# Per-group adjacency tensors in DRAM and a finer pipeline for the last group's neighbor product, combine and store

A Trainium2 kernel in raw Bass, reviewed for correctness before it was run.

## The reference

~~~python
import numpy as np
import jax
import jax.numpy as jnp
def _softmax(x, axis=-1):
    return jax.nn.softmax(x, axis=axis)
def _gelu(x):
    return jax.nn.gelu(x, approximate=True)
def _silu(x):
    return jax.nn.silu(x)
def _sigmoid(x):
    return jax.nn.sigmoid(x)
def _layernorm(x, axis=-1, eps=1e-05):
    m = jnp.mean(x, axis=axis, keepdims=True)
    v = jnp.var(x, axis=axis, keepdims=True)
    return (x - m) / jnp.sqrt(v + eps)
def _scatter_add(tgt, idx, src, axis=0):
    return tgt.at[idx].add(src)
def _segment_sum(src, seg, n):
    return jax.ops.segment_sum(src, seg, n)
kernel_name = 'mk_adj_preln_d1_adj_r2_53883b'
def setup_inputs(seed: int=0):
    np.random.seed(seed)
    _w = jnp.asarray
    def _rec_inputs():
        import jax
        import jax.numpy as jnp
        _gk = jax.random.key(seed)
        x = 8.953e-05 + 1 * jax.random.normal(jax.random.fold_in(_gk, 1), (5000, 64), jnp.float32)
        _w = (1.0 + jnp.arange(5000, dtype=jnp.float32)) ** (-0.5)
        _w = _w / _w.mean()
        _pij = jnp.clip(0.0032 * _w[:, None] * _w[None, :], 0.0, 1.0)
        _a = jax.random.uniform(jax.random.fold_in(_gk, 2), (5000, 5000)) < _pij
        _a = jnp.logical_or(_a, jnp.eye(5000, dtype=bool))
        _af = _a.astype(jnp.float32)
        _af = _af * jax.random.uniform(jax.random.fold_in(_gk, 3), (5000, 5000), jnp.float32, 0.05, 1)
        adj = _af
        return (x, adj)
    x, adj = _rec_inputs()
    def _L0_gnn_setup():
        import jax, jax.numpy as jnp
        import numpy as np
        N = 5000
        F = 64
        H = 64
        EPS = 1e-07
        key = jax.random.key(seed)
        k1, k2, k3, k4, k5 = jax.random.split(key, 5)
        x = jax.random.normal(k1, (N, F), dtype=jnp.float32)
        adj_matrix = jax.random.uniform(k2, (N, N), dtype=jnp.float32)
        num_neighbors = jax.random.uniform(k3, (N,), dtype=jnp.float32)
        fc_w = jax.random.normal(k4, (H, 2 * F), dtype=jnp.float32) / np.sqrt(2 * F)
        fc_b = jax.random.normal(k5, (H,), dtype=jnp.float32) * 0.01
        return {'x': x, 'adj_matrix': adj_matrix, 'num_neighbors': num_neighbors, 'fc_w': fc_w, 'fc_b': fc_b}
    _L0_gnn_all = _L0_gnn_setup()
    _L0_gnn_in = {k: v for k, v in _L0_gnn_all.items() if k in ('num_neighbors', 'fc_w', 'fc_b')}
    del _L0_gnn_all
    return {'x': x, 'adj': adj, 'L0_gnn_num_neighbors': _L0_gnn_in['num_neighbors'], 'L0_gnn_fc_w': _L0_gnn_in['fc_w'], 'L0_gnn_fc_b': _L0_gnn_in['fc_b']}
def reference(x, adj, L0_gnn_num_neighbors, L0_gnn_fc_w, L0_gnn_fc_b):
    import jax
    import jax.numpy as jnp
    def _L0_gnn_ref(x, adj_matrix, num_neighbors, fc_w, fc_b):
        import jax, jax.numpy as jnp
        import numpy as np
        N = 5000
        F = 64
        H = 64
        EPS = 1e-07
        neighbors = adj_matrix @ x
        neighbors = neighbors / (num_neighbors[:, None] + EPS)
        self_and_neighbor = jnp.concatenate([x, neighbors], axis=-1)
        out = self_and_neighbor @ fc_w.T + fc_b
        return jax.nn.relu(out)
    h = jnp.maximum(_layernorm(x, axis=-1), 0.0)
    x = x + _L0_gnn_ref(h, adj, L0_gnn_num_neighbors, L0_gnn_fc_w, L0_gnn_fc_b)
    return x
_drawn_inputs = setup_inputs
def setup_inputs(seed=0):
    import zlib
    import numpy as np
    out = dict(_drawn_inputs(seed))
    spreads = {}
    factors = {}
    for name, (base, spread) in spreads.items():
        noise = np.random.default_rng([zlib.crc32(name.encode()), seed]).standard_normal(out[name].shape)
        drawn = base * np.exp(spread * noise) if base else spread * noise
        out[name] = jnp.asarray(drawn.astype(out[name].dtype))
    for name, factor in factors.items():
        out[name] = (out[name] * factor).astype(out[name].dtype)
    return out
~~~

## The kernel before

This version passed the check below.

~~~python
from contextlib import ExitStack
import numpy as np
import concourse.bass as bass
from concourse import mybir
ALU = mybir.AluOpType
ACT = mybir.ActivationFunctionType
F32 = mybir.dt.float32
F32R = mybir.dt.float32r
AX_X = mybir.AxisListType.X
P = 128
BANK = 512
BANK_TILES = BANK // P
RAW = 7
PLAIN = 4
SPLITS = RAW - 1
EXTRA = 3
HALVES = 3
PEEL = (10, 17, 10)
LAST = 1
ROUND = 8
LN_EPS = 1e-5
DIV_EPS = 1e-7
def gnn_layer(nc, x, adj_t, num_neighbors, fc_t, fc_b, out):
    N, F = x.shape
    CH = N // P
    REM = N - CH * P
    TILES = CH + 1
    assert 0 < REM <= 32 and TILES % ROUND == 0 and all((CH - k - LAST) % RAW == 0 for k in PEEL) and 2 * F == P
    GROUPS = [(0, 16, 0), (16, 16, 4), (32, 8, 2)]
    G = len(GROUPS)
    assert sum(g[1] for g in GROUPS) == TILES
    WIDE = GROUPS[0][1] * P
    ROUNDS = TILES // ROUND
    REM_AT = 7
    SUMS_AT = HALVES - 1
    TRANSPOSE_AT = {1: 0, 4: 1, 7: 2, 9: 3, 11: 4}
    HT_AT = {c + HALVES: r for c, r in TRANSPOSE_AT.items()}
    SELF_AT = {c + 2: r for c, r in TRANSPOSE_AT.items()}
    SELF_OUT_AT = {c + HALVES: r for c, r in SELF_AT.items()}
    NEIGHBOR_AT = [{}, {5: 0, 8: 1}, {2: 2, 5: 3}]
    FINISH_AT = [{c + HALVES: r for c, r in k.items()} for k in NEIGHBOR_AT]
    def cols(g):
        t0, tiles, _ = GROUPS[g]
        return t0 * P, min(N, (t0 + tiles) * P) - t0 * P
    def banks(g):
        w = cols(g)[1]
        return [(GROUPS[g][2] + b, b * BANK, min(BANK, w - b * BANK)) for b in range(-(-w // BANK))]
    def plain(n, s):
        return s == PLAIN or (isinstance(n, int) and n < EXTRA)
    def split_index(q, s):
        return q * SPLITS + s - (s > PLAIN) - EXTRA
    def half_slot(s):
        return (s - (s > PLAIN)) % HALVES
    def half_slot_free(n, s):
        last = [s - d for d in range(1, RAW + 1) if (s - d) % RAW != PLAIN and half_slot((s - d) % RAW) == half_slot(s)][0]
        return n + (last - s) + 1
    with ExitStack() as ctx:
        def sb(name, shape, dt=F32):
            return ctx.enter_context(nc.sbuf_tensor(name, shape, dt))
        def sem(name):
            return ctx.enter_context(nc.semaphore(name))
        raw = [sb(f"raw{s}", [P, WIDE]) for s in range(RAW)]
        hi = [sb(f"hi{s}", [P, WIDE], F32R) for s in range(HALVES)]
        lo = [sb(f"lo{s}", [P, WIDE], F32R) for s in range(HALVES)]
        adj_rem = sb("adj_rem", [REM, WIDE])
        x_sb = sb("x_sb", [P, TILES, F])
        h_sb = sb("h_sb", [P, TILES, F])
        square = sb("square", [P, TILES, F])
        self_sb = sb("self_sb", [P, TILES, F])
        h_parts = sb("h_parts", [P, TILES, 2, F], F32R)
        w_split = [sb(f"w_split{s}", [P, 2 * F], F32R) for s in range(RAW)]
        w_plain = {s: sb(f"w_plain{s}", [P, 2 * F]) for s in (*range(EXTRA), PLAIN)}
        w_rem = sb("w_rem", [REM, 2 * F])
        ht = [sb(f"ht{i}", [F + 1, ROUND * P]) for i in range(2)]
        sums = sb("sums", [P, WIDE])
        prod = sb("prod", [P, ROUND * F])
        w_self = sb("w_self", [F + 1, F])
        w_nbr = sb("w_nbr", [2 * F, F])
        nn = sb("nn", [P, TILES])
        rnn = sb("rnn", [P, TILES])
        ident = sb("ident", [P, P])
        mean = sb("mean", [P, TILES])
        var = sb("var", [P, TILES])
        std = sb("std", [P, TILES])
        rstd = sb("rstd", [P, TILES])
        psum = [ctx.enter_context(nc.psum_tensor(f"bank{b}", [P, BANK], F32)) for b in range(8)]
        T_BANKS, S_BANK, Y_BANK = (2, 3), 0, [1, 1, 0, 1, 0]
        x_cleared = sem("x_cleared")
        x_loaded = [sem("x_loaded_first"), sem("x_loaded_rest")]
        nn_cleared = sem("nn_cleared")
        nn_loaded = sem("nn_loaded")
        weights_loaded = sem("weights_loaded")
        raw_loaded = [sem(f"raw_loaded{s}") for s in range(RAW)]
        rem_loaded = sem("rem_loaded")
        ln_dve = sem("ln_dve")
        ln_act = sem("ln_act")
        ident_cleared = sem("ident_cleared")
        ident_ready = sem("ident_ready")
        ones_ready = sem("ones_ready")
        h_hi_done = sem("h_hi_done")
        h_lo_done = sem("h_lo_done")
        plain_cleared = sem("plain_cleared")
        rem_ready = sem("rem_ready")
        staged = sem("staged")
        hi_done = sem("hi_done")
        lo_done = sem("lo_done")
        pe_done = sem("pe_done")
        rem_done = sem("rem_done")
        ht_transposed = sem("ht_transposed")
        ht_copied = sem("ht_copied")
        self_summed = sem("self_summed")
        self_copied = sem("self_copied")
        sums_copied = sem("sums_copied")
        y_ready = sem("y_ready")
        combine = sem("combine")
        out_ready = sem("out_ready")
        stored = sem("stored")
        rnn_chain = sem("rnn_chain")
        table_loaded = sem("table_loaded")
        LN_OPS = 8
        PARTS = [(0, ROUND), (ROUND, TILES)]
        x_main = x[0:CH * P, :].rearrange("(p t) f -> p t f", t=CH)
        nn_main = num_neighbors[0:CH * P].rearrange("(p t) -> p t", t=CH)
        nn_rem = num_neighbors[CH * P:N].rearrange("(p t) -> p t", t=1)
        out_main = out[0:CH * P, :].rearrange("(p t) f -> p t f", t=CH)
        bias_row = fc_b.rearrange("(a f) -> a f", a=1)
        def bcast(v):
            return v.unsqueeze(2).to_broadcast([P, v.shape[1], F])
        def steps(eng, g, step, between=None):
            def written_out(c):
                n = g * CH + c
                step(c, n, n // RAW, n % RAW)
            for c in range(PEEL[g]):
                written_out(c)
                if between is not None:
                    between(c)
            with eng.Fori(0, (CH - PEEL[g] - LAST) // RAW) as it:
                for j in range(RAW):
                    c0 = PEEL[g] + j
                    n0 = g * CH + c0
                    step(it * RAW + c0, it * RAW + n0, it + n0 // RAW, n0 % RAW)
            for c in range(CH - LAST, CH):
                written_out(c)
        def started(n, back):
            return not isinstance(n, int) or n >= back
        block = ctx.enter_context(nc.Block())
        @block.sync
        def _(sp):
            def load(g):
                c0, w = cols(g)
                def step(c, n, q, s):
                    if started(n, RAW):
                        if not plain(n - RAW, s):
                            sp.wait_ge(lo_done, split_index(q - 1, s) + 1)
                        else:
                            sp.wait_ge(pe_done, n - RAW + 1)
                    k0 = c * P
                    sp.dma_start(raw[s][:, 0:w], adj_t[bass.ds(k0, P), c0:c0 + w]).then_inc(raw_loaded[s], 16)
                return step
            def load_rem(g):
                c0, w = cols(g)
                if g:
                    sp.wait_ge(rem_done, g)
                sp.dma_start(adj_rem[:, 0:w], adj_t[CH * P:N, c0:c0 + w]).then_inc(rem_loaded, 16)
            def store(t0, t1):
                n_rows = min(t1, CH) - t0
                sp.dma_start(out_main[:, t0:t0 + n_rows, :], self_sb[:, t0:t0 + n_rows, :]).then_inc(stored, 16)
            sp.dma_start(x_sb[:, 0:ROUND, :], x_main[:, 0:ROUND, :]).then_inc(x_loaded[0], 16)
            sp.dma_start(x_sb[:, ROUND:CH, :], x_main[:, ROUND:CH, :]).then_inc(x_loaded[1], 16)
            sp.wait_ge(x_cleared, 1)
            sp.dma_start(x_sb[0:REM, CH, :], x[CH * P:N, :]).then_inc(x_loaded[1], 16)
            def between(g):
                def other(c):
                    if c == REM_AT - 2:
                        load_rem(g)
                    if g == 0 and c == RAW - 1:
                        load_small()
                return other
            def load_small():
                sp.wait_ge(table_loaded, 1)
                sp.dma_start(nn[:, 0:CH], nn_main).then_inc(nn_loaded, 16)
                sp.dma_start(nn[0:REM, CH:TILES], nn_rem).then_inc(nn_loaded, 16)
                sp.dma_start(w_self[0:F, :], fc_t[0:F, :]).then_inc(weights_loaded, 16)
                sp.dma_start(w_self[F:F + 1, :], bias_row).then_inc(weights_loaded, 16)
                sp.dma_start(w_nbr[0:F, :], fc_t[F:2 * F, :]).then_inc(weights_loaded, 16)
                sp.dma_start(w_nbr[F:2 * F, :], fc_t[F:2 * F, :]).then_inc(weights_loaded, 16)
            for g in range(G):
                steps(sp, g, load(g), between(g))
                if g:
                    t0, tiles, _ = GROUPS[g - 1]
                    sp.wait_ge(out_ready, (t0 + tiles) // ROUND)
                    store(t0, t0 + tiles)
            t0, tiles, _ = GROUPS[G - 1]
            sp.wait_ge(out_ready, TILES // ROUND)
            store(t0, t0 + tiles)
            sp.dma_start(out[CH * P:N, :], self_sb[0:REM, CH, :]).then_inc(stored, 16)
            sp.wait_ge(stored, 16 * (G + 1))
        @block.gpsimd
        def _(pool):
            nc.gpsimd.memset(ident[:], 0.0).then_inc(ident_cleared, 1)
            pool.wait_ge(ident_cleared, 1)
            nc.gpsimd.affine_select(out=ident[:], in_=ident[:], compare_op=ALU.not_equal, fill=1.0, base=0,
                                    pattern=[[-1, P]], channel_multiplier=1).then_inc(ident_ready, 1)
            pool.wait_ge(plain_cleared, len(w_plain) + 1)
            pool.wait_ge(h_hi_done, 1)
            pool.wait_ge(h_lo_done, 1)
            def step(c, n, q, s):
                if started(n, RAW):
                    pool.wait_ge(pe_done, n - RAW + 1)
                if not plain(n, s):
                    nc.gpsimd.tensor_copy(w_split[s][:].rearrange("p (a b f) -> p a b f", a=1, b=2),
                                          h_parts[:, bass.ds(c, 1), :, :]).then_inc(staged, 1)
                else:
                    nc.gpsimd.tensor_copy(w_plain[s][:, 0:F].rearrange("p (a f) -> p a f", a=1),
                                          h_sb[:, bass.ds(c, 1), :]).then_inc(staged, 1)
            def rest_of_h(c):
                if c == ROUND - 1:
                    pool.wait_ge(h_hi_done, 2)
                    pool.wait_ge(h_lo_done, 2)
                    nc.gpsimd.tensor_copy(w_rem[:, 0:F], h_sb[0:REM, CH, :]).then_inc(rem_ready, 1)
            for g in range(G):
                steps(pool, g, step, rest_of_h if g == 0 else None)
        @block.scalar
        def _(act):
            act.wait_ge(nn_cleared, 1)
            nc.scalar.activation(std[:, 0:1], nn[:, 0:1], ACT.Sqrt).then_inc(table_loaded, 1)
            def high(g):
                w = cols(g)[1]
                def step(c, n, q, s):
                    if plain(n, s):
                        return
                    act.wait_ge(raw_loaded[s], 16 * q + 16)
                    free = half_slot_free(n, s)
                    if not isinstance(free, int) or free > 0:
                        act.wait_ge(pe_done, free)
                    nc.scalar.activation(hi[half_slot(s)][:, 0:w], raw[s][:, 0:w], ACT.Copy).then_inc(hi_done, 1)
                return step
            def ln_square(part):
                t0, t1 = PARTS[part]
                act.wait_ge(ln_dve, LN_OPS * part + 3)
                nc.scalar.activation(square[:, t0:t1, :], h_sb[:, t0:t1, :], ACT.Square).then_inc(ln_act, 1)
            def ln_std(part):
                t0, t1 = PARTS[part]
                act.wait_ge(ln_dve, LN_OPS * part + 5)
                nc.scalar.activation(std[:, t0:t1], var[:, t0:t1], ACT.Sqrt).then_inc(ln_act, 1)
            def split_h(part):
                t0, t1 = PARTS[part]
                act.wait_ge(ln_dve, LN_OPS * (part + 1))
                nc.scalar.activation(h_parts[:, t0:t1, 0, :], h_sb[:, t0:t1, :], ACT.Copy).then_inc(h_hi_done, 1)
            def copy_ht(r):
                for i, b in enumerate(T_BANKS):
                    act.wait_ge(ht_transposed, 2 * r + i + 1)
                    if r >= 2 and i == 0:
                        act.wait_ge(self_summed, r - 1)
                    nc.scalar.activation(ht[r % 2][0:F, i * BANK:(i + 1) * BANK], psum[b][0:F, :],
                                         ACT.Copy).then_inc(ht_copied, 1)
            def copy_sums(g):
                act.wait_ge(pe_done, CH * (g + 1))
                if g:
                    act.wait_ge(y_ready, (GROUPS[g - 1][0] + GROUPS[g - 1][1]) // ROUND)
                for b, c0, w in banks(g):
                    nc.scalar.activation(sums[:, c0:c0 + w], psum[b][:, 0:w], ACT.Copy).then_inc(sums_copied, 1)
            ln_square(0)
            ln_std(0)
            split_h(0)
            ln_square(1)
            for g in range(G):
                def between(c, g=g):
                    if g == 0 and c in (3, 5):
                        (ln_std, split_h)[c // 5](1)
                    if g and c == SUMS_AT:
                        copy_sums(g - 1)
                    if g == 1 and c in HT_AT:
                        copy_ht(HT_AT[c])
                steps(act, g, high(g), between)
            copy_sums(G - 1)
        @block.vector
        def _(dve):
            nc.vector.memset(x_sb[:, CH, :], 0.0).then_inc(x_cleared, 1)
            nc.vector.memset(nn[:], 1.0).then_inc(nn_cleared, 1)
            for i in range(2):
                nc.vector.memset(ht[i][F:F + 1, :], 1.0).then_inc(ones_ready, 1)
            for w in (*w_plain.values(), w_rem):
                nc.vector.memset(w[:], 0.0).then_inc(plain_cleared, 1)
            def low(g):
                w = cols(g)[1]
                def step(c, n, q, s):
                    if plain(n, s):
                        return
                    dve.wait_ge(hi_done, split_index(q, s) + 1)
                    i = half_slot(s)
                    nc.vector.tensor_tensor(lo[i][:, 0:w], raw[s][:, 0:w], hi[i][:, 0:w].bitcast(F32),
                                            ALU.subtract).then_inc(lo_done, 1)
                return step
            def invert_neighbors():
                dve.wait_ge(nn_loaded, 32)
                nc.vector.tensor_scalar(nn[:], nn[:], DIV_EPS, None, ALU.add).then_inc(rnn_chain, 1)
                dve.wait_ge(rnn_chain, 1)
                nc.vector.reciprocal(rnn[:], nn[:]).then_inc(rnn_chain, 1)
            def center(part):
                t0, t1 = PARTS[part]
                if part:
                    dve.wait_ge(x_loaded[1], 32)
                else:
                    dve.wait_ge(x_loaded[0], 16)
                nc.vector.tensor_reduce(mean[:, t0:t1], x_sb[:, t0:t1, :], AX_X, ALU.add).then_inc(ln_dve, 1)
                dve.wait_ge(ln_dve, LN_OPS * part + 1)
                nc.vector.tensor_scalar(mean[:, t0:t1], mean[:, t0:t1], 1.0 / F, None, ALU.mult).then_inc(ln_dve, 1)
                dve.wait_ge(ln_dve, LN_OPS * part + 2)
                nc.vector.tensor_tensor(h_sb[:, t0:t1, :], x_sb[:, t0:t1, :], bcast(mean[:, t0:t1]),
                                        ALU.subtract).then_inc(ln_dve, 1)
            def variance(part):
                t0, t1 = PARTS[part]
                dve.wait_ge(ln_act, 2 * part + 1)
                nc.vector.tensor_reduce(var[:, t0:t1], square[:, t0:t1, :], AX_X, ALU.add).then_inc(ln_dve, 1)
                dve.wait_ge(ln_dve, LN_OPS * part + 4)
                nc.vector.tensor_scalar(var[:, t0:t1], var[:, t0:t1], 1.0 / F, LN_EPS, ALU.mult,
                                        ALU.add).then_inc(ln_dve, 1)
            def normalize(part):
                t0, t1 = PARTS[part]
                dve.wait_ge(ln_act, 2 * part + 2)
                nc.vector.reciprocal(rstd[:, t0:t1], std[:, t0:t1]).then_inc(ln_dve, 1)
                dve.wait_ge(ln_dve, LN_OPS * part + 6)
                nc.vector.tensor_tensor(h_sb[:, t0:t1, :], h_sb[:, t0:t1, :], bcast(rstd[:, t0:t1]),
                                        ALU.mult).then_inc(ln_dve, 1)
                dve.wait_ge(ln_dve, LN_OPS * part + 7)
                nc.vector.tensor_scalar(h_sb[:, t0:t1, :], h_sb[:, t0:t1, :], 0.0, None, ALU.max).then_inc(ln_dve, 1)
            def low_h(part):
                t0, t1 = PARTS[part]
                dve.wait_ge(h_hi_done, part + 1)
                nc.vector.tensor_tensor(h_parts[:, t0:t1, 1, :], h_sb[:, t0:t1, :],
                                        h_parts[:, t0:t1, 0, :].bitcast(F32), ALU.subtract).then_inc(h_lo_done, 1)
            def copy_self(r):
                dve.wait_ge(self_summed, r + 1)
                nc.vector.tensor_copy(self_sb[:, r * ROUND:(r + 1) * ROUND, :],
                                      psum[S_BANK][:].rearrange("p (t f) -> p t f", f=F)).then_inc(self_copied, 1)
            def finish(r):
                t = slice(r * ROUND, (r + 1) * ROUND)
                p3 = prod[:].rearrange("p (t f) -> p t f", f=F)
                dve.wait_ge(y_ready, r + 1)
                if r == 0:
                    dve.wait_ge(rnn_chain, 2)
                nc.vector.tensor_tensor(p3, psum[Y_BANK[r]][:].rearrange("p (t f) -> p t f", f=F),
                                        bcast(rnn[:, t]), ALU.mult).then_inc(combine, 1)
                dve.wait_ge(combine, 2 * r + 1)
                dve.wait_ge(self_copied, r + 1)
                nc.vector.tensor_tensor(self_sb[:, t, :], p3, self_sb[:, t, :], ALU.add).then_inc(combine, 1)
                dve.wait_ge(combine, 2 * r + 2)
                nc.vector.scalar_tensor_tensor(self_sb[:, t, :], self_sb[:, t, :], 0.0, x_sb[:, t, :],
                                               ALU.max, ALU.add).then_inc(out_ready, 1)
            center(0)
            variance(0)
            normalize(0)
            low_h(0)
            center(1)
            variance(1)
            for g in range(G):
                def between(c, g=g):
                    if g == 0 and c in (3, 5):
                        (normalize, low_h)[c // 5](1)
                    if g == 0 and c == PEEL[g] - 1:
                        invert_neighbors()
                    if g == 1 and c in SELF_OUT_AT:
                        copy_self(SELF_OUT_AT[c])
                    if c in FINISH_AT[g]:
                        finish(FINISH_AT[g][c])
                steps(dve, g, low(g), between)
            finish(GROUPS[G - 1][0] // ROUND)
        @block.tensor
        def _(pe):
            def transpose_h(r):
                if r:
                    pe.wait_ge(ht_copied, 2 * r)
                else:
                    pe.wait_ge(sums_copied, len(banks(0)))
                for i in range(ROUND):
                    t = r * ROUND + i
                    b = T_BANKS[i // BANK_TILES]
                    last = nc.tensor.transpose(psum[b][0:F, (i % BANK_TILES) * P:(i % BANK_TILES + 1) * P],
                                               h_sb[:, t, :], ident[:])
                    if i % BANK_TILES == BANK_TILES - 1:
                        last.then_inc(ht_transposed, 1)
            def self_part(r):
                pe.wait_ge(ht_copied, 2 * (r + 1))
                if r:
                    pe.wait_ge(self_copied, r)
                for i in range(ROUND):
                    last = nc.tensor.matmul(psum[S_BANK][:, i * F:(i + 1) * F],
                                            ht[r % 2][:, i * P:(i + 1) * P], w_self[:], start=True, stop=True)
                last.then_inc(self_summed, 1)
            def neighbor_part(r, g):
                i0 = r * ROUND - GROUPS[g][0]
                before = sum(len(banks(k)) for k in range(g))
                pe.wait_ge(sums_copied, before + min(len(banks(g)), -(-(i0 + ROUND) // BANK_TILES)))
                users = [k for k in range(r) if Y_BANK[k] == Y_BANK[r]]
                if users:
                    pe.wait_ge(combine, 2 * users[-1] + 1)
                for i in range(ROUND):
                    last = nc.tensor.matmul(psum[Y_BANK[r]][:, i * F:(i + 1) * F],
                                            sums[:, (i0 + i) * P:(i0 + i + 1) * P], w_nbr[:], start=True, stop=True)
                last.then_inc(y_ready, 1)
            def remainder(g):
                pe.wait_ge(rem_ready, 1)
                pe.wait_ge(rem_loaded, 16 * (g + 1))
                for b, c0, w in banks(g):
                    last = nc.tensor.matmul(psum[b][:, 0:w], w_rem[:], adj_rem[:, c0:c0 + w], start=False, stop=False)
                last.then_inc(rem_done, 1)
            def multiply(g):
                def step(c, n, q, s):
                    first = isinstance(c, int) and c == 0
                    end = isinstance(c, int) and c == CH - 1
                    pe.wait_ge(staged, n + 1)
                    if not plain(n, s):
                        i = half_slot(s)
                        pe.wait_ge(hi_done, split_index(q, s) + 1)
                        for b, c0, w in banks(g):
                            nc.tensor.matmul(psum[b][:, 0:w], w_split[s][:], hi[i][:, c0:c0 + w],
                                             start=first, stop=False)
                        pe.wait_ge(lo_done, split_index(q, s) + 1)
                        for b, c0, w in banks(g):
                            last = nc.tensor.matmul(psum[b][:, 0:w], w_split[s][:], lo[i][:, c0:c0 + w],
                                                    start=False, stop=end)
                    else:
                        pe.wait_ge(raw_loaded[s], 16 * q + 16)
                        for b, c0, w in banks(g):
                            last = nc.tensor.matmul(psum[b][:, 0:w], w_plain[s][:], raw[s][:, c0:c0 + w],
                                                    start=first, stop=end)
                    last.then_inc(pe_done, 1)
                return step
            for g in range(G):
                if g == 2:
                    pe.wait_ge(ht_copied, 2 * (TILES // ROUND))
                def between(c, g=g):
                    if c == REM_AT:
                        remainder(g)
                    if g == 1 and c in SELF_AT:
                        self_part(SELF_AT[c])
                    if g == 1 and c in TRANSPOSE_AT:
                        transpose_h(TRANSPOSE_AT[c])
                    if c in NEIGHBOR_AT[g]:
                        neighbor_part(NEIGHBOR_AT[g][c], g - 1)
                steps(pe, g, multiply(g), between)
                if g == 0:
                    pe.wait_ge(ident_ready, 1)
                    pe.wait_ge(ones_ready, 2)
                    pe.wait_ge(weights_loaded, 64)
            neighbor_part(GROUPS[G - 1][0] // ROUND, G - 1)
def kernel(x, adj, L0_gnn_num_neighbors, L0_gnn_fc_w, L0_gnn_fc_b):
    import concourse.bacc as _bacc
    from concourse.bass_utils import run_bass_kernel_spmd as _run
    x = np.ascontiguousarray(x)
    n, f = x.shape
    whole = n // P * P
    order = np.concatenate([np.arange(whole).reshape(P, whole // P).T.ravel(), np.arange(whole, n)])
    arrays = {
        "x": x,
        "adj_t": np.ascontiguousarray(np.asarray(adj)[order][:, order].T),
        "num_neighbors": np.ascontiguousarray(L0_gnn_num_neighbors),
        "fc_t": np.ascontiguousarray(np.asarray(L0_gnn_fc_w).T),
        "fc_b": np.ascontiguousarray(L0_gnn_fc_b),
    }
    nc = _bacc.Bacc("TRN2", target_bir_lowering=False, num_devices=1)
    args = [nc.dram_tensor(k, v.shape, mybir.dt.from_np(v.dtype), kind="ExternalInput").ap() for k, v in arrays.items()]
    out = nc.dram_tensor("out", (n, f), F32, kind="ExternalOutput").ap()
    gnn_layer(nc, *args, out)
    r = _run(nc, [arrays], core_ids=[0])
    return r.results[0]["out"]
~~~

## The change

The transposed adjacency is split on the host into one contiguous tensor per column group, with rows padded to 64 elements, so that each load reads rows of its own tensor. The tail is shortened by cutting the last group's eight tiles into two pieces of four. Each piece has its own PSUM evacuation (ScalarE for the first bank, VectorE for the second), neighbor product, combine step and store. The store of the remainder rows moves to the ScalarE DMA queue so that it runs beside the last store from the sync queue.

~~~diff
--- before.py
+++ after.py
@@ -19,15 +19,16 @@
 LAST = 1
 ROUND = 8
 LN_EPS = 1e-5
 DIV_EPS = 1e-7
-def gnn_layer(nc, x, adj_t, num_neighbors, fc_t, fc_b, out):
+GROUPS = [(0, 16, 0), (16, 16, 4), (32, 8, 2)]
+ALIGN = 64
+def gnn_layer(nc, x, adj_groups, num_neighbors, fc_t, fc_b, out):
     N, F = x.shape
     CH = N // P
     REM = N - CH * P
     TILES = CH + 1
     assert 0 < REM <= 32 and TILES % ROUND == 0 and all((CH - k - LAST) % RAW == 0 for k in PEEL) and 2 * F == P
-    GROUPS = [(0, 16, 0), (16, 16, 4), (32, 8, 2)]
     G = len(GROUPS)
     assert sum(g[1] for g in GROUPS) == TILES
     WIDE = GROUPS[0][1] * P
     ROUNDS = TILES // ROUND
@@ -83,9 +84,12 @@
         var = sb("var", [P, TILES])
         std = sb("std", [P, TILES])
         rstd = sb("rstd", [P, TILES])
         psum = [ctx.enter_context(nc.psum_tensor(f"bank{b}", [P, BANK], F32)) for b in range(8)]
-        T_BANKS, S_BANK, Y_BANK = (2, 3), 0, [1, 1, 0, 1, 0]
+        T_BANKS, S_BANK = (2, 3), 0
+        PIECES = [(0, 8, 1), (8, 16, 1), (16, 24, 0), (24, 32, 1), (32, 36, 0), (36, 40, 1)]
+        END = 4
+        assert (G * CH - 1) % RAW == PLAIN
         x_cleared = sem("x_cleared")
         x_loaded = [sem("x_loaded_first"), sem("x_loaded_rest")]
         nn_cleared = sem("nn_cleared")
         nn_loaded = sem("nn_loaded")
@@ -112,8 +116,11 @@
         self_copied = sem("self_copied")
         sums_copied = sem("sums_copied")
         y_ready = sem("y_ready")
         combine = sem("combine")
+        bank_done = sem("bank_done")
+        last_sums_copied = sem("last_sums_copied")
+        rem_stored = sem("rem_stored")
         out_ready = sem("out_ready")
         stored = sem("stored")
         rnn_chain = sem("rnn_chain")
         table_loaded = sem("table_loaded")
@@ -146,23 +153,23 @@
         block = ctx.enter_context(nc.Block())
         @block.sync
         def _(sp):
             def load(g):
-                c0, w = cols(g)
+                w = cols(g)[1]
                 def step(c, n, q, s):
                     if started(n, RAW):
                         if not plain(n - RAW, s):
                             sp.wait_ge(lo_done, split_index(q - 1, s) + 1)
                         else:
                             sp.wait_ge(pe_done, n - RAW + 1)
                     k0 = c * P
-                    sp.dma_start(raw[s][:, 0:w], adj_t[bass.ds(k0, P), c0:c0 + w]).then_inc(raw_loaded[s], 16)
+                    sp.dma_start(raw[s][:, 0:w], adj_groups[g][bass.ds(k0, P), 0:w]).then_inc(raw_loaded[s], 16)
                 return step
             def load_rem(g):
-                c0, w = cols(g)
+                w = cols(g)[1]
                 if g:
                     sp.wait_ge(rem_done, g)
-                sp.dma_start(adj_rem[:, 0:w], adj_t[CH * P:N, c0:c0 + w]).then_inc(rem_loaded, 16)
+                sp.dma_start(adj_rem[:, 0:w], adj_groups[g][CH * P:N, 0:w]).then_inc(rem_loaded, 16)
             def store(t0, t1):
                 n_rows = min(t1, CH) - t0
                 sp.dma_start(out_main[:, t0:t0 + n_rows, :], self_sb[:, t0:t0 + n_rows, :]).then_inc(stored, 16)
             sp.dma_start(x_sb[:, 0:ROUND, :], x_main[:, 0:ROUND, :]).then_inc(x_loaded[0], 16)
@@ -187,15 +194,14 @@
             for g in range(G):
                 steps(sp, g, load(g), between(g))
                 if g:
                     t0, tiles, _ = GROUPS[g - 1]
-                    sp.wait_ge(out_ready, (t0 + tiles) // ROUND)
+                    sp.wait_ge(out_ready, 2 * g)
                     store(t0, t0 + tiles)
-            t0, tiles, _ = GROUPS[G - 1]
-            sp.wait_ge(out_ready, TILES // ROUND)
-            store(t0, t0 + tiles)
-            sp.dma_start(out[CH * P:N, :], self_sb[0:REM, CH, :]).then_inc(stored, 16)
-            sp.wait_ge(stored, 16 * (G + 1))
+            for k in range(END, len(PIECES)):
+                sp.wait_ge(out_ready, k + 1)
+                store(PIECES[k][0], PIECES[k][1])
+            sp.wait_ge(stored, 16 * (G - 1 + len(PIECES) - END))
         @block.gpsimd
         def _(pool):
             nc.gpsimd.memset(ident[:], 0.0).then_inc(ident_cleared, 1)
             pool.wait_ge(ident_cleared, 1)
@@ -254,12 +260,15 @@
                         act.wait_ge(self_summed, r - 1)
                     nc.scalar.activation(ht[r % 2][0:F, i * BANK:(i + 1) * BANK], psum[b][0:F, :],
                                          ACT.Copy).then_inc(ht_copied, 1)
             def copy_sums(g):
-                act.wait_ge(pe_done, CH * (g + 1))
                 if g:
-                    act.wait_ge(y_ready, (GROUPS[g - 1][0] + GROUPS[g - 1][1]) // ROUND)
-                for b, c0, w in banks(g):
+                    act.wait_ge(y_ready, 2 * g)
+                if g < G - 1:
+                    act.wait_ge(pe_done, CH * (g + 1))
+                else:
+                    act.wait_ge(bank_done, 1)
+                for b, c0, w in banks(g)[:1 if g == G - 1 else None]:
                     nc.scalar.activation(sums[:, c0:c0 + w], psum[b][:, 0:w], ACT.Copy).then_inc(sums_copied, 1)
             ln_square(0)
             ln_std(0)
             split_h(0)
@@ -273,8 +282,11 @@
                     if g == 1 and c in HT_AT:
                         copy_ht(HT_AT[c])
                 steps(act, g, high(g), between)
             copy_sums(G - 1)
+            act.wait_ge(out_ready, len(PIECES))
+            act.dma_start(out[CH * P:N, :], self_sb[0:REM, CH, :]).then_inc(rem_stored, 16)
+            act.wait_ge(rem_stored, 16)
         @block.vector
         def _(dve):
             nc.vector.memset(x_sb[:, CH, :], 0.0).then_inc(x_cleared, 1)
             nc.vector.memset(nn[:], 1.0).then_inc(nn_cleared, 1)
@@ -333,22 +345,28 @@
             def copy_self(r):
                 dve.wait_ge(self_summed, r + 1)
                 nc.vector.tensor_copy(self_sb[:, r * ROUND:(r + 1) * ROUND, :],
                                       psum[S_BANK][:].rearrange("p (t f) -> p t f", f=F)).then_inc(self_copied, 1)
-            def finish(r):
-                t = slice(r * ROUND, (r + 1) * ROUND)
-                p3 = prod[:].rearrange("p (t f) -> p t f", f=F)
-                dve.wait_ge(y_ready, r + 1)
-                if r == 0:
+            def finish(k):
+                t0, t1, b = PIECES[k]
+                t = slice(t0, t1)
+                p3 = prod[:, 0:(t1 - t0) * F].rearrange("p (t f) -> p t f", f=F)
+                dve.wait_ge(y_ready, k + 1)
+                if k == 0:
                     dve.wait_ge(rnn_chain, 2)
-                nc.vector.tensor_tensor(p3, psum[Y_BANK[r]][:].rearrange("p (t f) -> p t f", f=F),
+                nc.vector.tensor_tensor(p3, psum[b][:, 0:(t1 - t0) * F].rearrange("p (t f) -> p t f", f=F),
                                         bcast(rnn[:, t]), ALU.mult).then_inc(combine, 1)
-                dve.wait_ge(combine, 2 * r + 1)
-                dve.wait_ge(self_copied, r + 1)
+                dve.wait_ge(combine, 2 * k + 1)
+                dve.wait_ge(self_copied, -(-t1 // ROUND))
                 nc.vector.tensor_tensor(self_sb[:, t, :], p3, self_sb[:, t, :], ALU.add).then_inc(combine, 1)
-                dve.wait_ge(combine, 2 * r + 2)
+                dve.wait_ge(combine, 2 * k + 2)
                 nc.vector.scalar_tensor_tensor(self_sb[:, t, :], self_sb[:, t, :], 0.0, x_sb[:, t, :],
                                                ALU.max, ALU.add).then_inc(out_ready, 1)
+            def copy_last_sums():
+                b, c0, w = banks(G - 1)[1]
+                dve.wait_ge(y_ready, END)
+                dve.wait_ge(bank_done, 2)
+                nc.vector.tensor_copy(sums[:, c0:c0 + w], psum[b][:, 0:w]).then_inc(last_sums_copied, 1)
             center(0)
             variance(0)
             normalize(0)
             low_h(0)
@@ -364,9 +382,11 @@
                         copy_self(SELF_OUT_AT[c])
                     if c in FINISH_AT[g]:
                         finish(FINISH_AT[g][c])
                 steps(dve, g, low(g), between)
-            finish(GROUPS[G - 1][0] // ROUND)
+            copy_last_sums()
+            for k in range(END, len(PIECES)):
+                finish(k)
         @block.tensor
         def _(pe):
             def transpose_h(r):
                 if r:
@@ -387,17 +407,22 @@
                 for i in range(ROUND):
                     last = nc.tensor.matmul(psum[S_BANK][:, i * F:(i + 1) * F],
                                             ht[r % 2][:, i * P:(i + 1) * P], w_self[:], start=True, stop=True)
                 last.then_inc(self_summed, 1)
-            def neighbor_part(r, g):
-                i0 = r * ROUND - GROUPS[g][0]
-                before = sum(len(banks(k)) for k in range(g))
-                pe.wait_ge(sums_copied, before + min(len(banks(g)), -(-(i0 + ROUND) // BANK_TILES)))
-                users = [k for k in range(r) if Y_BANK[k] == Y_BANK[r]]
+            def neighbor_part(k):
+                t0, t1, b = PIECES[k]
+                g = [t0 >= first for first, _, _ in GROUPS].count(True) - 1
+                i0 = t0 - GROUPS[g][0]
+                if k == len(PIECES) - 1:
+                    pe.wait_ge(last_sums_copied, 1)
+                else:
+                    before = sum(len(banks(j)) for j in range(g))
+                    pe.wait_ge(sums_copied, before + (i0 + t1 - t0) // BANK_TILES)
+                users = [j for j in range(k) if PIECES[j][2] == b]
                 if users:
                     pe.wait_ge(combine, 2 * users[-1] + 1)
-                for i in range(ROUND):
-                    last = nc.tensor.matmul(psum[Y_BANK[r]][:, i * F:(i + 1) * F],
+                for i in range(t1 - t0):
+                    last = nc.tensor.matmul(psum[b][:, i * F:(i + 1) * F],
                                             sums[:, (i0 + i) * P:(i0 + i + 1) * P], w_nbr[:], start=True, stop=True)
                 last.then_inc(y_ready, 1)
             def remainder(g):
                 pe.wait_ge(rem_ready, 1)
@@ -424,9 +449,12 @@
                         pe.wait_ge(raw_loaded[s], 16 * q + 16)
                         for b, c0, w in banks(g):
                             last = nc.tensor.matmul(psum[b][:, 0:w], w_plain[s][:], raw[s][:, c0:c0 + w],
                                                     start=first, stop=end)
-                    last.then_inc(pe_done, 1)
+                            if end and g == G - 1:
+                                last.then_inc(bank_done, 1)
+                    if not (end and g == G - 1):
+                        last.then_inc(pe_done, 1)
                 return step
             for g in range(G):
                 if g == 2:
                     pe.wait_ge(ht_copied, 2 * (TILES // ROUND))
@@ -437,31 +465,34 @@
                         self_part(SELF_AT[c])
                     if g == 1 and c in TRANSPOSE_AT:
                         transpose_h(TRANSPOSE_AT[c])
                     if c in NEIGHBOR_AT[g]:
-                        neighbor_part(NEIGHBOR_AT[g][c], g - 1)
+                        neighbor_part(NEIGHBOR_AT[g][c])
                 steps(pe, g, multiply(g), between)
                 if g == 0:
                     pe.wait_ge(ident_ready, 1)
                     pe.wait_ge(ones_ready, 2)
                     pe.wait_ge(weights_loaded, 64)
-            neighbor_part(GROUPS[G - 1][0] // ROUND, G - 1)
+            for k in range(END, len(PIECES)):
+                neighbor_part(k)
 def kernel(x, adj, L0_gnn_num_neighbors, L0_gnn_fc_w, L0_gnn_fc_b):
     import concourse.bacc as _bacc
     from concourse.bass_utils import run_bass_kernel_spmd as _run
     x = np.ascontiguousarray(x)
     n, f = x.shape
     whole = n // P * P
     order = np.concatenate([np.arange(whole).reshape(P, whole // P).T.ravel(), np.arange(whole, n)])
-    arrays = {
-        "x": x,
-        "adj_t": np.ascontiguousarray(np.asarray(adj)[order][:, order].T),
-        "num_neighbors": np.ascontiguousarray(L0_gnn_num_neighbors),
-        "fc_t": np.ascontiguousarray(np.asarray(L0_gnn_fc_w).T),
-        "fc_b": np.ascontiguousarray(L0_gnn_fc_b),
-    }
+    adj_t = np.asarray(adj)[order][:, order].T
+    arrays = {"x": x}
+    for g, (first, tiles, _) in enumerate(GROUPS):
+        part = adj_t[:, first * P:(first + tiles) * P]
+        arrays[f"adj_group{g}"] = np.ascontiguousarray(np.pad(part, ((0, 0), (0, -part.shape[1] % ALIGN))))
+    arrays["num_neighbors"] = np.ascontiguousarray(L0_gnn_num_neighbors)
+    arrays["fc_t"] = np.ascontiguousarray(np.asarray(L0_gnn_fc_w).T)
+    arrays["fc_b"] = np.ascontiguousarray(L0_gnn_fc_b)
     nc = _bacc.Bacc("TRN2", target_bir_lowering=False, num_devices=1)
-    args = [nc.dram_tensor(k, v.shape, mybir.dt.from_np(v.dtype), kind="ExternalInput").ap() for k, v in arrays.items()]
+    ap = {k: nc.dram_tensor(k, v.shape, mybir.dt.from_np(v.dtype), kind="ExternalInput").ap() for k, v in arrays.items()}
     out = nc.dram_tensor("out", (n, f), F32, kind="ExternalOutput").ap()
-    gnn_layer(nc, *args, out)
+    gnn_layer(nc, ap["x"], [ap[f"adj_group{g}"] for g in range(len(GROUPS))], ap["num_neighbors"], ap["fc_t"],
+              ap["fc_b"], out)
     r = _run(nc, [arrays], core_ids=[0])
     return r.results[0]["out"]
~~~

## The check

The check is the build for the chip, then a run in the instruction-level simulator with its race detector on. The run must end, and the outputs must be finite and agree with the reference within bounds. The ways it can end:

A. it passes
B. a data race: two accesses to the same memory (SBUF, PSUM or DRAM) that nothing orders, a PSUM bank conflict among them
C. a semaphore race: a wait that different increments can meet, or an increment or clear that is not ordered with a wait and can change what the wait sees
D. deadlock or hang: instructions wait on each other for ever, whether the build finds the cycle, the simulator stops, or the run times out
E. NaN or inf turns up in an output or on the way
F. wrong values: finite, but they differ from the reference by more than the check allows
G. a read of memory that was never written or still holds another tile's data, or an access out of bounds
H. the build refuses the kernel: no space, an operand or instruction that the hardware rules do not allow, or a check of the builder such as low-precision accumulation
I. the chip stops the program with an error

## The review, before the run

Sizes: N=5000, CH=39, REM=8, TILES=40. Group 2 has 904 columns: bank 2 holds 0:512 and bank 3 holds 512:904.

**Last multiply step.** This is the riskiest place, because `pe_done` is no longer incremented there. Step n=116 has 116 % 7 = 4 = `PLAIN`, so the plain branch runs. It emits one matmul per bank, each with `last.then_inc(bank_done, 1)`. `pe_done` therefore ends at 116. The largest remaining waits on it are 110 (sync and GpSimd at n=116) and 78 (`copy_sums(1)`). ScalarE's `half_slot_free` waits belong to earlier steps and never need 117. No wait is orphaned.

**Early evacuation.** ScalarE waits for `bank_done` ≥ 1 and reads bank 2 while PE may still write bank 3. These are different banks. All earlier bank 2 matmuls, the remainder included, precede this one on PE, and it carries `stop=end`. VectorE waits for `bank_done` ≥ 2 before it reads bank 3. Only PE increments this semaphore, and it does so in order.

**`sums`.**
- Before overwriting, both writers wait for `y_ready` ≥ 4, so pieces 2 and 3 have finished reading.
- PE waited for `sums_copied` ≥ 8 before piece 3, so ScalarE's older writes are ordered before VectorE's write.
- The new writes, 0:512 and 512:904, are disjoint.
- Piece 4 waits for 8 + 4//4 = 9. ScalarE makes 4+4+1 = 9 copies.
- Piece 5 waits for `last_sums_copied` ≥ 1 and reads 512:1024. Columns 904:1024 keep finite group 1 data, which PE already waited for at piece 2. They reach only the unused rows of tile 39, as before.

**Waits of the other pieces.** Pieces 0 to 3 wait for `sums_copied` ≥ 2, 4, 6 and 8, as before. The group lookup gives 0,0,1,1,2,2.

**Output banks.**
- Piece 4 uses bank 0; its last user is piece 2, so it waits for `combine` ≥ 5.
- Piece 5 uses bank 1; its last user is piece 3, so it waits for `combine` ≥ 7.
- The increment 2k+1 sits on the VectorE instruction that reads the bank, so each write-after-read is closed.
- `finish(4)` reads bank 0 while PE writes bank 1, so they do not collide.

**`finish`.** `-(-t1 // ROUND)` gives 1,2,3,4,5,5 against five `self_copied` increments. `prod` is rewritten only after the previous piece's wait for `combine` ≥ 2k+2, which covers its reader. The rounded-down widths (256 columns) match in PSUM, `prod`, `rnn` and `self_sb`.

**Deadlock.** At the tail, PE waits on ScalarE, which waits on `bank_done`. VectorE's copy needs `bank_done` and `y_ready` 4, both produced before piece 4. `finish(4)` needs only `y_ready` 5, and PE's piece 5 needs nothing from `finish(4)`. There is no cycle. Swapping the two waits in `copy_sums` adds no condition.

**Stores.**
- `out_ready` reaches 6. Sync waits for 2, 4, 5 and 6.
- `store(32,36)` moves four tiles, and `store(36,40)` moves min(40,39)−36 = 3.
- There are four stores, matching `16 * (G - 1 + len(PIECES) - END)` = 64.
- `store(32,36)` overlaps `finish(5)`, which writes only tiles 36:40.
- ScalarE stores the remainder after `out_ready` ≥ 6 and waits on its own semaphore. Its DRAM rows 4992:5000 are disjoint from `out_main`. A plain fp32 DMA is legal on that queue.

**Host layout.** Column slices 0:2048, 2048:4096 and 4096:5000 keep the old order. The last is padded by 56 to 960. Loads read `0:w` with w=904, so padding is never read and nothing runs out of bounds. Row slices with `bass.ds(k0, P)` keep their old bounds. The DMA sources of groups 0 and 1 are now contiguous, an ordinary shape for a 128-partition load.

**Numerics.** The products and their order are unchanged. The second bank's copy moves to VectorE as an fp32 copy.

The place deserving least trust is the tail handoff through `bank_done`, `sums_copied` and `last_sums_copied`; its counts and orderings close.

A 91%, B 3%, C 1%, D 1%, E 0.5%, F 1%, G 1%, H 1%, I 0.5%.

Forecast: A

## The result

The version passed the check.

## Why

The tail works because each shortened dependency has its own count and every count closes.

**The last product.** The riskiest edit takes one increment away from `pe_done`. 117 steps run, and the last is n = 116 with 116 % 7 = 4. It is written out by `for c in range(CH - LAST, CH)`, so `end` is true and it takes the plain branch; `assert (G * CH - 1) % RAW == PLAIN` guards that. `pe_done` stops at 116. The highest wait left on it is 113: ScalarE at n = 115, where `half_slot_free` gives 115 - 3 + 1. Sync and GpSimd need 110 at n = 116. The earlier `act.wait_ge(pe_done, CH * (g + 1))` would need 117 for the last group, and `if g < G - 1` diverts it to `bank_done`. Had that wait stayed, ScalarE would never get past it, and TensorE's piece 4, which waits for ScalarE's ninth copy, would hang too (not run).

**Two evacuations.** The final step increments `bank_done` after bank 2, then after bank 3. ScalarE waits for 1 and reads bank 2; VectorE runs `dve.wait_ge(bank_done, 2)` and reads bank 3. A wait of 1 on VectorE would let it read bank 3 beside the last matmul into it, a race on one bank (not run).

**Separate counters for `sums`.** ScalarE makes 4 + 4 + 1 = 9 copies, and piece 4 waits for 8 + 1 = 9. Piece 5 waits for `last_sums_copied`, which only VectorE increments. Had both engines raised `sums_copied`, VectorE's copy could have met the wait for nine while columns 0:512 were still old (not run). Leaving `banks(g)` whole in `copy_sums` would have had both engines write 512:904 with no order between them (not run).

**Overwriting `sums`.** Both writers wait for `y_ready` at 4, after which pieces 2 and 3 have read it. These waits are partly repeated elsewhere: `bank_done` follows piece 3 in TensorE's order, and VectorE has already run `finish(3)`, which waits for `y_ready` 4. Columns 904:1024 keep group 1 data; they feed only tile 39 partitions beyond the eight stored.

**Output banks and combine.** Piece 4 takes bank 0 after `combine` 5, piece 5 takes bank 1 after `combine` 7. Each is the first increment of the previous user's `finish`, on the instruction that reads the bank. `-(-t1 // ROUND)` asks for five `self_copied` for both tail pieces, the number `copy_self` gives.

**Stores.** `out_ready` rises by one per piece. Sync waits for 2, 4, 5 and 6, and makes four stores: 16 * (3 - 1 + 6 - 4) = 64. Leaving the old `(t0 + tiles) // ROUND` would give the same 2 and 4. Once `out_ready` is 5, the only writes to `self_sb` still to come are those of `finish(5)`, to tiles 36:40, so the store of 32:36 may overlap them. ScalarE's store waits for 6 and counts on `rem_stored`.

**Layout.** The last group is 904 columns padded to 960, and loads read `0:w`, so the padding never enters a product.

The pass shows that these orders hold together. No run leaves out a wait, so it does not settle which waits are strictly needed. No timing is shown, so whether the padding, the split or the second store queue saves time is open.

## On a chip

The skill's PSUM page reports that two engines on different banks run clean on trn2, which supports ScalarE reading bank 2 while TensorE writes bank 3. Nothing shown says how closely the chip's `F32R` products match the simulator's, or how fast the kernel runs there.

## The review in hindsight

The forecast was right. The deciding step was counting `pe_done` against its remaining waiters once the last step stopped incrementing it, together with giving ScalarE and VectorE their own counts: nine for `sums_copied`, one for `last_sums_copied`. Following the tail from `bank_done` to the two copies, the two neighbor pieces and the stores then showed no cycle.

One statement was inexact. "The largest remaining waits on it are 110 (sync and GpSimd at n=116) and 78" leaves out ScalarE, whose `half_slot_free` wait at n = 115 asks for 113. The next sentence covered ScalarE only with "never need 117" and gave no largest value. The conclusion stands, since 113 is below 116, but the largest wait should have been computed from `half_slot_free`: with s = 3, the previous user of that half slot is three steps back.

## What to carry to other kernels

When a change moves the last increment of a counter to another semaphore, list every wait on the old counter, compute the largest value any engine asks for, and compare it with the new total. When a copy is divided between two engines, give each its own semaphore, so that a count can be met by one engine's work only. When PSUM is evacuated bank by bank, check that each reader's count covers its own bank's last matmul; the Trainium skill's PSUM page says to guard by bank and quadrant.
